# A change to a kernel

A Trainium2 kernel in Tile for eight cores. Each change is traced through the code before it is run; then its result is given, and at the end why.

## The inputs

From the reference program:

~~~python
kernel_name = 'mk_flamingo_gated_d1_seqx_r8_df9345'
~~~

The reference program's inputs, by name, type and shape, before any split over the cores:

~~~text
x: bfloat16 [8, 256, 128]
ctx_1024: bfloat16 [8, 256, 128]
g_xattn: bfloat16 [1]
g_ffn: bfloat16 [1]
L0_xattn_Wq: bfloat16 [128, 128]
L0_xattn_bq: bfloat16 [128]
L0_xattn_Wk: bfloat16 [128, 128]
L0_xattn_bk: bfloat16 [128]
L0_xattn_Wv: bfloat16 [128, 128]
L0_xattn_bv: bfloat16 [128]
L0_xattn_Er: bfloat16 [256, 8]
L0_ffn_gate_w: bfloat16 [15, 128]
L0_ffn_fc1_w: bfloat16 [15, 256, 128]
L0_ffn_fc1_b: bfloat16 [15, 256]
L0_ffn_geglu_mult: bfloat16 [15, 128]
L0_ffn_fc2_w: bfloat16 [15, 128, 128]
L0_ffn_fc2_b: bfloat16 [15, 128]
L0_ffn_s_fc1_w: bfloat16 [512, 128]
L0_ffn_s_fc1_b: bfloat16 [512]
L0_ffn_s_geglu_mult: bfloat16 [256]
L0_ffn_s_fc2_w: bfloat16 [128, 256]
L0_ffn_s_fc2_b: bfloat16 [128]
~~~

## The kernel

This version passes the check below. Lines that stand in the diff are not repeated here, as marked.

~~~python
# ... lines 1 to 365 stand in the diff
~~~

## The check

Each version is built for the chip and then run in the instruction-level simulator with its race detector on. The run must end, and the outputs must be finite and agree with the reference within bounds. A version can fail by a data race, a semaphore race, a deadlock, NaN or inf, wrong values, a read of memory that it has not written, or a refusal by the build. The simulator fills memory that was never written with NaN and refuses most reads of bytes that still belong to an earlier tile. Tile gives a tile its slot at its first write; tiles of one tag take their slots in the order in which the code first writes them, while other ready work may be reordered; a deadlock over slots is found when the kernel is built.

## Change 1, to the kernel above

~~~diff
--- before.py
+++ after.py
@@ -1,365 +1,383 @@
 import numpy as np
 import concourse.bass as bass
-import concourse.tile as tile
 from concourse import mybir
 BF = mybir.dt.bfloat16
 F32 = mybir.dt.float32
+U32 = mybir.dt.uint32
 ACT = mybir.ActivationFunctionType
 ALU = mybir.AluOpType
-PSUM = bass.MemoryType.PSUM
 C0 = 132
 IPW = 516
 BIG = -1.0e30
 SCALE = 8.0 ** -0.5
+ALL8 = ("core_a", "core_b", "hbm")
 def input_shard_spec():
-    return {
-        "x": (("core_a", "core_b", "hbm"), None, None),
-        "ctx_1024": (("core_a", "core_b", "hbm"), None, None),
-    }
+    return {"x": (ALL8, None, None), "ctx_1024": (ALL8, None, None)}
 def _consts():
     import ml_dtypes
     p = np.arange(128)
     ipad = (np.arange(IPW)[None, :] == p[:, None] + C0).astype(np.float32)
     mask1 = np.repeat((p[:, None] // 8 == np.arange(16)[None, :]).astype(np.float32)[:, :, None], 32, 2)
     m4 = ((p[:, None] % 32) // 8 == np.arange(4)[None, :]).astype(np.float32)
-    pp = p[:, None, None, None]
-    sel = (pp == 8 * np.arange(16)[None, :, None, None] + np.arange(8)[None, None, None, :]) * np.ones((1, 1, 4, 1))
-    caus = np.where(np.arange(128)[None, :] > p[:, None], BIG, 0.0).astype(np.float32)
-    c = lambda a: np.ascontiguousarray(a.reshape(128, -1)).astype(ml_dtypes.bfloat16)
-    return c(ipad), np.concatenate([c(caus), c(m4), c(mask1), c(sel)], 1)
+    causal = np.where(np.arange(384)[None, :] - np.arange(32)[:, None] >= 256, BIG, 0.0)
+    causal = np.repeat(causal[:, None, :], 3, 1)
+    c = lambda a: np.ascontiguousarray(a.reshape(a.shape[0], -1)).astype(ml_dtypes.bfloat16)
+    return c(ipad), np.concatenate([c(m4), c(mask1)], 1), c(causal)
 def kernel(tc, ins, outs):
     nc = tc.nc
-    ipad_np, cst_np = _consts()
+    ipad_np, cst_np, cau_np = _consts()
     ipad_d = nc.inline_tensor(ipad_np, name="ipad_c")
     cst_d = nc.inline_tensor(cst_np, name="cst_c")
+    cau_d = nc.inline_tensor(cau_np, name="cau_c")
     out = outs[0]
-    x_d = ins["x"]
-    ctx_d = ins["ctx_1024"]
+    def order(later, earlier, why):
+        tc.add_manual_dep(later.ins, earlier.ins.name, mybir.DependencyInfo(
+            mybir.DependencyClass.NoSync, mybir.DependencyReason.DATA), reason=why)
     with (
         tc.sbuf_pool(name="sb", bufs=1) as sb,
-        tc.sbuf_pool(name="wk", bufs=2) as wk,
+        tc.sbuf_pool(name="wk", bufs=3) as wk,
+        tc.psum_pool(name="ps", bufs=2) as ps,
     ):
-        nc.scalar.preload_act_table_set("natural_log_exp_and_others")
+        pre1 = nc.scalar.preload_act_table_set("natural_log_exp_and_others")
         x_sb = sb.tile([128, 2, 128], BF, name="x_sb")
-        nc.sync.dma_start(x_sb[:], x_d[0].rearrange("(b p) d -> p b d", p=128))
+        ctx_sb = sb.tile([128, 2, 128], BF, name="ctx_sb")
         ipad = sb.tile([128, IPW], BF, name="ipad")
+        wqkv = sb.tile([128, 3, 128], BF, name="wqkv")
+        wq2 = sb.tile([128, 128], BF, name="wq2")
+        bk = sb.tile([128, 1], BF, name="bk")
+        er = sb.tile([128, 2, 8], BF, name="er")
+        cst = sb.tile([128, 516], BF, name="cst")
+        ErS = sb.tile([128, 3, 384], BF, name="ErS")
+        gx = sb.tile([128, 2], BF, name="gx")
+        bv_bc = sb.tile([128, 128], BF, name="bv_bc")
+        w1n = sb.tile([128, 17, 2, 128], BF, name="w1n")
+        w2n = sb.tile([128, 17, 128], BF, name="w2n")
+        mu = sb.tile([17, 128], BF, name="mu")
+        gwn = sb.tile([16, 128], BF, name="gwn")
+        fb = sb.tile([128, 128], BF, name="fb")
+        w1T = sb.tile([128, 17, 2, 128], BF, name="w1T")
+        w2T = sb.tile([128, 17, 128], BF, name="w2T")
+        nc.sync.dma_start(x_sb[:], ins["x"][0].rearrange("(p b) d -> p b d", b=2))
         nc.scalar.dma_start(ipad[:], ipad_d[:, :])
-        wqkv = sb.tile([128, 3, 128], BF, name="wqkv")
         nc.sync.dma_start(wqkv[:, 0, :], ins["L0_xattn_Wq"][:, :])
-        bqk = sb.tile([128, 2], BF, name="bqk")
-        with nc.allow_non_contiguous_dma(reason="bias column"):
-            nc.scalar.dma_start(bqk[:, 0:1], ins["L0_xattn_bq"][:].rearrange("(p o) -> p o", o=1))
-            nc.scalar.dma_start(bqk[:, 1:2], ins["L0_xattn_bk"][:].rearrange("(p o) -> p o", o=1))
-        ctx_sb = sb.tile([128, 2, 128], BF, name="ctx_sb")
-        nc.sync.dma_start(ctx_sb[:], ctx_d[0].rearrange("(b p) d -> p b d", p=128))
-        nc.scalar.dma_start(wqkv[:, 1, :], ins["L0_xattn_Wk"][:, :])
-        nc.scalar.dma_start(wqkv[:, 2, :], ins["L0_xattn_Wv"][:, :])
-        er = sb.tile([128, 2, 8], BF, name="er")
+        with nc.allow_non_contiguous_dma(reason="bias columns"):
+            nc.scalar.dma_start(wq2[:, 127:128], ins["L0_xattn_bq"][:].rearrange("(p o) -> p o", o=1))
+        nc.sync.dma_start(ctx_sb[:], ins["ctx_1024"][0].rearrange("(p b) d -> p b d", b=2))
+        nc.scalar.dma_start(cst[:], cst_d[:, :])
         nc.sync.dma_start(er[:], ins["L0_xattn_Er"][:, :].rearrange("(b p) d -> p b d", p=128))
-        NCST = 128 + 4 + 512 + 512
-        cst = sb.tile([128, NCST], BF, name="cst")
-        nc.sync.dma_start(cst[:], cst_d[:, :])
-        gx = sb.tile([128, 2], BF, name="gx")
-        nc.scalar.dma_start(gx[:, 0:1], ins["g_xattn"][:].partition_broadcast(128))
-        nc.scalar.dma_start(gx[:, 1:2], ins["g_ffn"][:].partition_broadcast(128))
-        bv_bc = sb.tile([128, 128], BF, name="bv_bc")
-        nc.sync.dma_start(bv_bc[:], ins["L0_xattn_bv"][:].partition_broadcast(128))
-        w1n = sb.tile([128, 17, 2, 128], BF, name="w1n")
+        nc.sync.dma_start(wqkv[:, 1, :], ins["L0_xattn_Wk"][:, :])
+        with nc.allow_non_contiguous_dma(reason="bias columns"):
+            nc.sync.dma_start(bk[:], ins["L0_xattn_bk"][:].rearrange("(p o) -> p o", o=1))
+        nc.sync.dma_start(ErS[96:128, :, :].rearrange("p a b -> p (a b)"), cau_d[:, :])
+        nc.sync.dma_start(wqkv[:, 2, :], ins["L0_xattn_Wv"][:, :])
         sfc1 = ins["L0_ffn_s_fc1_w"][:, :].rearrange("(t u p) d -> p u t d", t=2, u=2)
-        nc.sync.dma_start(w1n[:, 0, :, :], sfc1[:, 0])
-        nc.sync.dma_start(w1n[:, 1, :, :], sfc1[:, 1])
         fc1 = ins["L0_ffn_fc1_w"][:, :, :].rearrange("e (t p) d -> p e t d", t=2)
-        w2n = sb.tile([128, 17, 128], BF, name="w2n")
-        sm = sb.tile([51, 128], BF, name="sm")
-        gwn = sb.tile([16, 128], BF, name="gwn")
-        nc.sync.dma_start(sm[0:4, :], ins["L0_ffn_s_fc1_b"][:].rearrange("(t p) -> t p", p=128))
-        nc.sync.dma_start(sm[4:34, :], ins["L0_ffn_fc1_b"][:, :].rearrange("e (t p) -> (e t) p", t=2))
-        nc.sync.dma_start(sm[34:36, :], ins["L0_ffn_s_geglu_mult"][:].rearrange("(t p) -> t p", p=128))
-        nc.sync.dma_start(sm[36:51, :], ins["L0_ffn_geglu_mult"][:, :])
-        nc.sync.dma_start(gwn[0:15, :], ins["L0_ffn_gate_w"][:, :])
-        fb = sb.tile([16, 128], BF, name="fb")
+        nc.sync.dma_start(gx[:, 0:1], ins["g_xattn"][:].partition_broadcast(128))
+        for u in range(2):
+            nc.sync.dma_start(w1n[:, u, :, :], sfc1[:, u])
+        for k in range(3):
+            nc.sync.dma_start(w1n[:, 2 + 5 * k:7 + 5 * k, :, :], fc1[:, 5 * k:5 * k + 5])
+            if k == 0:
+                nc.sync.dma_start(bv_bc[:], ins["L0_xattn_bv"][:].partition_broadcast(128))
+                nc.sync.dma_start(gwn[0:15, :], ins["L0_ffn_gate_w"][:, :])
+                for t in range(2):
+                    nc.sync.dma_start(
+                        w1T[127:128, 0:2, t, :],
+                        ins["L0_ffn_s_fc1_b"][256 * t:256 * t + 256].rearrange("(o u f) -> o u f", o=1, u=2))
+                nc.sync.dma_start(
+                    w1T[127:128, 2:17, :, :].rearrange("p u t f -> p (u t f)"),
+                    ins["L0_ffn_fc1_b"][:, :].rearrange("(o e) f -> o (e f)", o=1))
+        nc.sync.dma_start(mu[0:2, :], ins["L0_ffn_s_geglu_mult"][:].rearrange("(t p) -> t p", p=128))
+        nc.sync.dma_start(mu[2:17, :], ins["L0_ffn_geglu_mult"][:, :])
+        nc.sync.dma_start(w2n[:, 0:2, :], ins["L0_ffn_s_fc2_w"][:, :].rearrange("d (u f) -> d u f", u=2))
+        nc.sync.dma_start(w2n[:, 2:17, :], ins["L0_ffn_fc2_w"][:, :, :].rearrange("e d f -> d e f"))
         nc.sync.dma_start(fb[0:15, :], ins["L0_ffn_fc2_b"][:, :])
         nc.sync.dma_start(fb[15:16, :], ins["L0_ffn_s_fc2_b"][:].rearrange("(o d) -> o d", o=1))
-        for k in range(3):
-            nc.sync.dma_start(w1n[:, 2 + 5 * k:7 + 5 * k, :, :], fc1[:, 5 * k:5 * k + 5])
-        nc.scalar.dma_start(w2n[:, 0:2, :], ins["L0_ffn_s_fc2_w"][:, :].rearrange("d (u f) -> d u f", u=2))
-        nc.sync.dma_start(w2n[:, 2:17, :], ins["L0_ffn_fc2_w"][:, :, :].rearrange("e d f -> d e f"))
-        caus = cst[:, 0:128]
-        m4 = cst[:, 128:132]
-        mask1 = cst[:, 132:644].rearrange("p (h i) -> p h i", i=32)
-        sel = cst[:, 644:1156].rearrange("p (h m) -> p h m", m=32)
+        nc.sync.dma_start(gx[:, 1:2], ins["g_ffn"][:].partition_broadcast(128))
         ident = ipad[:, C0:C0 + 128]
+        m4 = cst[:, 0:4]
+        mask1 = cst[:, 4:516].rearrange("p (h i) -> p h i", i=32)
+        def zero(eng, t):
+            eng.memset(t.bitcast(U32), 0)
         eps = sb.tile([128, 1], F32, name="eps")
         nc.vector.memset(eps[:], 1e-5)
-        tg = sb.tile([128, 2], F32, name="tg")
-        gab = sb.tile([128, 2], F32, name="gab")
-        gsg = sb.tile([128, 2], F32, name="gsg")
-        nc.vector.tensor_scalar(gsg[:], gx[:], 0.0, 2.0, ALU.is_ge, ALU.mult)
-        nc.vector.tensor_scalar(gsg[:], gsg[:], -1.0, None, ALU.add)
-        nc.vector.tensor_tensor(gab[:], gx[:], gsg[:], ALU.mult)
-        nc.scalar.activation(gab[:], gab[:], ACT.Exp, scale=-2.0)
-        gden = sb.tile([128, 2], F32, name="gden")
-        nc.vector.tensor_scalar(gden[:], gab[:], 1.0, None, ALU.add)
-        nc.vector.reciprocal(gden[:], gden[:])
-        nc.vector.tensor_scalar(gab[:], gab[:], -1.0, 1.0, ALU.mult, ALU.add)
-        nc.vector.tensor_tensor(gab[:], gab[:], gden[:], ALU.mult)
-        nc.vector.tensor_tensor(tg[:], gab[:], gsg[:], ALU.mult)
-        def layernorm(src, dst):
-            st = wk.tile([128, 6], F32, name="st")
-            mv = wk.tile([128, 2], F32, name="mv")
-            rs = wk.tile([128, 1], F32, name="rs")
-            nc.vector.bn_stats(st[:], src)
-            nc.vector.bn_aggr(mv[:], st[:])
-            nc.scalar.activation(rs[:], mv[:, 1:2], ACT.Ln, bias=eps[:])
-            nc.scalar.activation(rs[:], rs[:], ACT.Exp, scale=-0.5)
-            nc.vector.tensor_scalar(dst, src, mv[:, 0:1], rs[:], ALU.subtract, ALU.mult)
-        w1T = sb.tile([128, 17, 2, 128], BF, name="w1T")
-        w2T = sb.tile([128, 17, 128], BF, name="w2T")
         xh = sb.tile([128, 2, 128], BF, name="xh")
-        x1 = sb.tile([128, 2, 128], F32, name="x1")
+        nc.vector.memset(xh[:, :, 127:128], 1.0)
+        erz = sb.tile([128, 2, 544], BF, name="erz")
+        zero(nc.vector, erz[:].rearrange("p a b -> p (a b)"))
+        zero(nc.vector, ErS[0:96, :, :].rearrange("p a b -> p (a b)"))
+        xT = sb.tile([128, 264], BF, name="xT")
+        zero(nc.vector, xT[:, 256:264])
         V1 = sb.tile([128, 2, 16, 9], BF, name="V1")
         nc.gpsimd.memset(V1[:, :, :, 8:9], 1.0)
-        ErS = sb.tile([128, 4, 384], BF, name="ErS")
-        nc.gpsimd.memset(ErS[:], 0.0)
-        erz = sb.tile([128, 2, 544], BF, name="erz")
-        nc.gpsimd.memset(erz[:], 0.0)
+        xh2 = sb.tile([128, 2, 128], BF, name="xh2")
+        nc.gpsimd.memset(xh2[:, :, 127:128], 1.0)
+        comb = sb.tile([128, 2, 128], BF, name="comb")
+        nc.gpsimd.memset(comb[:], 0.0)
+        nc.gpsimd.memset(comb[:, :, 15:16], 1.0)
+        nc.gpsimd.memset(fb[:], 0.0)
         W1 = [sb.tile([128, 16, 32], BF, name=f"W1_{i}") for i in range(8)]
-        W2 = [sb.tile([128, 16, 8, 4], BF, name=f"W2_{i}") for i in range(2)]
-        PT = [sb.tile([128, 16, 128], BF, name=f"PT_{i}") for i in range(3)]
+        W2 = [sb.tile([128, 16, 11, 4], BF, name=f"W2_{i}") for i in range(2)]
+        PTa = sb.tile([128, 16, 256], BF, name="PTa")
+        PTb = sb.tile([128, 16, 128], BF, name="PTb")
         qT = sb.tile([128, 256], BF, name="qT")
         kT = sb.tile([128, 256], BF, name="kT")
-        xT = sb.tile([128, 256], BF, name="xT")
         cT = sb.tile([128, 256], BF, name="cT")
         wT = sb.tile([128, 3, 128], BF, name="wT")
+        wqR = sb.tile([128, 16, 4, 8], BF, name="wqR")
+        x1 = sb.tile([128, 2, 128], F32, name="x1")
         xb = sb.tile([128, 2, 128], F32, name="xb")
-        with (
-            tc.psum_pool(name="ps_s", bufs=2) as ps_s,
-            tc.psum_pool(name="ps_m", bufs=2) as ps_m,
-            tc.psum_pool(name="ps_r", bufs=1) as ps_r,
-        ):
-            for b in range(2):
-                layernorm(x_sb[:, b, :], xh[:, b, :])
-            nc.vector.memset(xh[:, :, 127:128], 1.0)
+        def layernorm(src, dst):
+            mv = wk.tile([128, 2, 2], F32, name="mv")
+            rs = wk.tile([128, 2], F32, name="rs")
+            for b in range(2):
+                st = wk.tile([128, 6], F32, name="st")
+                nc.vector.bn_stats(st[:], src[:, b, :])
+                nc.vector.bn_aggr(mv[:, b, :], st[:])
+            nc.scalar.activation(rs[:], mv[:, :, 1], ACT.Ln, bias=eps[:])
+            last = nc.scalar.activation(rs[:], rs[:], ACT.Exp, scale=-0.5)
+            for b in range(2):
+                nc.vector.tensor_scalar(dst[:, b, 0:127], src[:, b, 0:127], mv[:, b, 0:1], rs[:, b:b + 1],
+                                        ALU.subtract, ALU.mult)
+            return last
+        def mtile(shape, dt, name):
+            return ps.tile(shape, dt, name=name, tag="m")
+        for b in range(2):
+            nc.vector.tensor_copy(
+                erz[:, b, :].rearrange("p (i c) -> p i c", c=136)[:, :, 0:128].rearrange(
+                    "p i (s e) -> p i s e", e=32)[:, :, 0:3, 0:8],
+                er[:, b, :].unsqueeze(1).unsqueeze(1).to_broadcast([128, 4, 3, 8]))
+        layernorm(x_sb, xh)
+        nc.vector.tensor_scalar(wq2[:, 0:127], wqkv[:, 0, 0:127], wqkv[:, 0, 127:128], None, ALU.subtract)
+        tq = mtile([128, 128], BF, "tq")
+        nc.tensor.transpose(tq[:], wq2[:], ident)
+        nc.scalar.copy(wqR[:], tq[:].rearrange("p (h d) -> p h d", d=8).unsqueeze(2).to_broadcast([128, 16, 4, 8]))
+        nc.vector.tensor_copy(wT[:, 0, :], tq[:])
+        t1 = mtile([128, 2, 128], BF, "t1")
+        for b in range(2):
+            nc.tensor.transpose(t1[:, b, :], xh[:, b, :], ident)
+        nc.vector.tensor_copy(xT[:, 0:256].rearrange("d (p b) -> d b p", b=2), t1[:])
+        q_ps = mtile([128, 256], F32, "q_ps")
+        nc.tensor.matmul(q_ps[:], wT[:, 0, :], xT[:, 0:256], start=True, stop=True)
+        nc.vector.tensor_copy(qT[:], q_ps[:])
+        for f in range(2):
+            nc.gpsimd.tensor_copy(W2[f][96:128], ident[96:128, 96:100].unsqueeze(1).unsqueeze(1).to_broadcast([32, 16, 11, 4]))
+        def build_w2(f):
+            xv = xT[:, 132 * f:132 * f + 132].rearrange("p (k s i) -> p k s i", s=3, i=4)
+            for hb in range(2):
+                rp = ps.tile([128, 8, 11, 4], F32, name="rp", tag="r")
+                for h in range(8):
+                    for s in range(3):
+                        nc.tensor.matmul(rp[32 * s:32 * s + 32, h, :, :],
+                                         wqR[:, 8 * hb + h, :, :].rearrange("p a b -> p (a b)"),
+                                         xv[:, :, s, :], start=True, stop=True)
+                nc.vector.tensor_tensor(
+                    W2[f][0:96, 8 * hb:8 * hb + 8, :, :], rp[0:96],
+                    m4[0:96].unsqueeze(1).unsqueeze(1).to_broadcast([96, 8, 11, 4]), ALU.mult)
+        def build_w1(ic):
+            nc.vector.tensor_tensor(
+                W1[ic][:], qT[:, 32 * ic:32 * ic + 32].unsqueeze(1).to_broadcast([128, 16, 32]), mask1, ALU.mult)
+        build_w2(0)
+        build_w1(0)
+        build_w1(1)
+        tk = mtile([128, 2, 128], BF, "tk")
+        for i in range(2):
+            nc.tensor.transpose(tk[:, i, :], wqkv[:, 1 + i, :], ident)
+        nc.scalar.copy(wT[:, 1:3, :], tk[:])
+        t2 = mtile([128, 2, 128], BF, "t2")
+        for b in range(2):
+            nc.tensor.transpose(t2[:, b, :], ctx_sb[:, b, :], ident)
+        nc.scalar.copy(cT[:].rearrange("d (p b) -> d b p", b=2), t2[:])
+        bk32 = sb.tile([128, 1], F32, name="bk32")
+        nc.gpsimd.tensor_copy(bk32[:], bk[:])
+        k_ps = mtile([128, 256], F32, "k_ps")
+        nc.tensor.matmul(k_ps[:], wT[:, 1, :], cT[:], start=True, stop=True)
+        nc.scalar.activation(kT[:], k_ps[:], ACT.Identity, bias=bk32[:])
+        e_ps = mtile([128, 384], F32, "e_ps")
+        n = 0
+        for b in range(2):
+            for i in range(4):
+                st_c = C0 - 128 * b - i
+                nc.tensor.matmul(
+                    e_ps[:], erz[:, b, 128 * i:128 * i + 128],
+                    ipad[:, st_c:st_c + 384], start=(n == 0), stop=(n == 7))
+                n += 1
+        for s in range(3):
+            nc.scalar.copy(ErS[32 * s:32 * s + 32, s, :], e_ps[32 * s:32 * s + 32, :])
+        v_ps = mtile([128, 2, 128], F32, "v_ps")
+        for b in range(2):
+            nc.tensor.matmul(v_ps[:, b, :], cT[:, 128 * b:128 * b + 128], wT[:, 2, :], start=True, stop=True)
+        nc.scalar.copy(V1[:, :, :, 0:8], v_ps[:].rearrange("p b (h d) -> p b h d", d=8))
+        def score_bank(S, ic, jb):
+            nc.tensor.matmul(S, kT[:, 128 * jb:128 * jb + 128], W1[ic][:], start=True, stop=False,
+                             skip_group_check=True)
+            for gi in range(8):
+                g = 8 * ic + gi
+                s, slot = g % 3, g // 3
+                c0 = 255 - 4 * g + 128 * jb
+                nc.tensor.matmul(S[:, :, 4 * gi:4 * gi + 4], ErS[:, s, c0:c0 + 128],
+                                 W2[slot // 11][:, :, slot % 11, :], start=False,
+                                 stop=(gi == 7), skip_group_check=True)
+        def scores(icp, jb):
+            S = ps.tile([128, 2, 16, 32], F32, name="S", tag="S")
+            for u in range(2):
+                score_bank(S[:, u, :, :], 2 * icp + u, jb)
+            pt, i0 = (PTa, 64 * icp) if jb == 0 else (PTb, 64 * icp - 128)
+            return nc.scalar.activation(
+                pt[:, :, i0:i0 + 64].rearrange("p h (u i) -> p u h i", u=2), S[:], ACT.Exp, scale=SCALE)
+        scores(0, 0)
+        build_w2(1)
+        for icp in (1, 2, 3):
+            build_w1(2 * icp)
+            build_w1(2 * icp + 1)
+        for icp, jb in ((1, 0), (2, 0), (3, 0), (2, 1), (3, 1)):
+            scores(icp, jb)
+        tg = sb.tile([128, 2], F32, name="tg")
+        ta = sb.tile([128, 2], F32, name="ta")
+        tb = sb.tile([128, 2], F32, name="tb")
+        tsg = sb.tile([128, 2], F32, name="tsg")
+        nc.scalar.activation(ta[:], gx[:], ACT.Abs)
+        nc.scalar.activation(tsg[:], gx[:], ACT.Sign)
+        nc.scalar.activation(ta[:], ta[:], ACT.Exp, scale=-2.0)
+        nc.vector.tensor_scalar(tb[:], ta[:], 1.0, None, ALU.add)
+        nc.vector.reciprocal(tb[:], tb[:])
+        nc.vector.tensor_scalar(ta[:], ta[:], -1.0, 1.0, ALU.mult, ALU.add)
+        nc.vector.tensor_tensor(ta[:], ta[:], tb[:], ALU.mult)
+        nc.vector.tensor_tensor(tg[:], ta[:], tsg[:], ALU.mult)
+        nc.vector.scalar_tensor_tensor(
+            xb[:], bv_bc[:].unsqueeze(1).to_broadcast([128, 2, 128]), tg[:, 0:1], x_sb[:], ALU.mult, ALU.add)
+        w1s = sb.tile([128, 17, 2, 128], BF, name="w1s")
+        for u0, u1 in ((0, 2), (2, 7), (7, 12), (12, 17)):
+            nc.gpsimd.tensor_tensor(w1s[:, u0:u1], w1n[:, u0:u1],
+                                    w1n[:, u0:u1, :, 127:128].to_broadcast([128, u1 - u0, 2, 128]), ALU.subtract)
+        gws = sb.tile([16, 128], BF, name="gws")
+        nc.gpsimd.tensor_tensor(gws[0:15, :], gwn[0:15, :], gwn[0:15, 127:128].to_broadcast([15, 128]), ALU.subtract)
+        muT = sb.tile([128, 17], BF, name="muT")
+        gT = sb.tile([128, 16], BF, name="gT")
+        tm = mtile([128, 64], BF, "tm")
+        nc.tensor.transpose(tm[:, 0:17], mu[:], ident[0:17, 0:17])
+        nc.tensor.transpose(tm[:, 32:47], gws[0:15, :], ident[0:15, 0:15])
+        nc.vector.tensor_copy(muT[:], tm[:, 0:17])
+        nc.vector.tensor_copy(gT[:, 0:15], tm[:, 32:47])
+        def tr_w2(u0, u1):
+            t = ps.tile([128, 8, 128], BF, name="tw", tag="r")
+            for u in range(u0, u1):
+                nc.tensor.transpose(t[:, u - u0, :], w2n[:, u, :], ident)
+            nc.vector.tensor_tensor(w2T[:, u0:u1, :], t[:, 0:u1 - u0, :],
+                                    muT[:, u0:u1].unsqueeze(2).to_broadcast([128, u1 - u0, 128]), ALU.mult)
+        def tr_w1(u0, u1):
+            t = ps.tile([128, 8, 128], BF, name="tw", tag="r")
+            for u in range(u0, u1):
+                for k in range(2):
+                    nc.tensor.transpose(t[:, 2 * (u - u0) + k, :], w1s[:, u, k, :], ident)
+            nc.vector.tensor_copy(w1T[0:127, u0:u1, :, :].rearrange("p u t f -> p (u t) f"), t[0:127, 0:2 * (u1 - u0), :])
+        tr_w1(0, 3)
+        tr_w1(3, 7)
+        tr_w2(0, 8)
+        tr_w1(7, 11)
+        tr_w1(11, 14)
+        tr_w2(8, 16)
+        tr_w1(14, 17)
+        tr_w2(16, 17)
+        def weighted_values():
+            O = mtile([128, 2, 16, 9], F32, "O")
+            first = True
+            for b in range(2):
+                for h in range(16):
+                    nc.tensor.matmul(O[:, b, h, :], PTa[:, h, :].rearrange("j (p b) -> j b p", b=2)[:, b, :],
+                                     V1[:, 0, h, :], start=first, stop=False, skip_group_check=True)
+                    first = False
+            for b in range(2):
+                for h in range(16):
+                    nc.tensor.matmul(O[64:128, b, h, :], PTb[:, h, :].rearrange("j (p b) -> j b p", b=2)[:, b, :],
+                                     V1[:, 1, h, :], start=False, stop=True, skip_group_check=True)
+            rec = wk.tile([128, 2, 16], F32, name="rec")
+            nc.vector.reciprocal(rec[:], O[:, :, :, 8])
+            at = wk.tile([128, 2, 16, 8], F32, name="at")
             nc.vector.scalar_tensor_tensor(
-                xb[:], bv_bc[:].unsqueeze(1).to_broadcast([128, 2, 128]), tg[:, 0:1], x_sb[:], ALU.mult, ALU.add)
-            wq2 = sb.tile([128, 128], BF, name="wq2")
-            nc.vector.tensor_scalar(wq2[:, 0:127], wqkv[:, 0, 0:127], wqkv[:, 0, 127:128], None, ALU.subtract)
-            nc.vector.tensor_copy(wq2[:, 127:128], bqk[:, 0:1])
-            t0 = ps_m.tile([128, 2, 2, 128], BF, name="t0", tag="m")
-            nc.tensor.transpose(t0[:, 0, 0, :], wq2[:], ident)
-            nc.tensor.transpose(t0[:, 0, 1, :], wqkv[:, 1, :], ident)
-            nc.tensor.transpose(t0[:, 1, 0, :], wqkv[:, 2, :], ident)
-            nc.scalar.copy(wT[:].rearrange("p a b -> p (a b)"), t0[:].rearrange("p a c b -> p (a c b)")[:, 0:384])
-            t1 = ps_m.tile([128, 256], BF, name="t1", tag="m")
-            for b in range(2):
-                nc.tensor.transpose(t1[:, 128 * b:128 * b + 128], xh[:, b, :], ident)
-            nc.vector.tensor_copy(xT[:], t1[:])
-            t2 = ps_m.tile([128, 256], BF, name="t2", tag="m")
-            for b in range(2):
-                nc.tensor.transpose(t2[:, 128 * b:128 * b + 128], ctx_sb[:, b, :], ident)
-            nc.scalar.copy(cT[:], t2[:])
-            q_ps = ps_m.tile([128, 256], F32, name="q_ps", tag="m")
-            nc.tensor.matmul(q_ps[:], wT[:, 0, :], xT[:], start=True, stop=True)
-            nc.vector.tensor_copy(qT[:], q_ps[:])
-            k_ps = ps_m.tile([128, 256], F32, name="k_ps", tag="m")
-            nc.tensor.matmul(k_ps[:], wT[:, 1, :], cT[:], start=True, stop=True)
-            bk32 = sb.tile([128, 1], F32, name="bk32")
-            nc.vector.tensor_copy(bk32[:], bqk[:, 1:2])
-            nc.scalar.activation(kT[:], k_ps[:], ACT.Identity, bias=bk32[:])
-            v_ps = ps_m.tile([128, 2, 128], F32, name="v_ps", tag="m")
-            for b in range(2):
-                nc.tensor.matmul(v_ps[:, b, :], cT[:, 128 * b:128 * b + 128], wT[:, 2, :], start=True, stop=True)
-            for b in range(2):
-                nc.scalar.copy(V1[:, b, :, 0:8], v_ps[:, b, :].rearrange("p (h d) -> p h d", d=8))
-            for b in range(2):
-                nc.vector.tensor_copy(
-                    erz[:, b, :].rearrange("p (i c) -> p i c", c=136)[:, :, 0:128].rearrange(
-                        "p i (s e) -> p i s e", e=32)[:, :, :, 0:8],
-                    er[:, b, :].unsqueeze(1).unsqueeze(1).to_broadcast([128, 4, 4, 8]))
-            e_ps = ps_m.tile([128, 384], F32, name="e_ps", tag="m")
-            n = 0
-            for b in range(2):
-                for i in range(4):
-                    st_c = C0 - 128 * b - i
-                    nc.tensor.matmul(
-                        e_ps[:], erz[:, b, 128 * i:128 * i + 128],
-                        ipad[:, st_c:st_c + 384], start=(n == 0), stop=(n == 7))
-                    n += 1
-            for s in range(4):
-                nc.scalar.copy(ErS[32 * s:32 * s + 32, s, :], e_ps[32 * s:32 * s + 32, :])
-            rp = [ps_r.tile([128, 8, 16, 4], F32, name=f"rp{i}") for i in range(2)]
-            qv = qT[:].rearrange("p (k s i) -> p k s i", s=4, i=4)
-            for h in range(16):
-                for s in range(4):
-                    nc.tensor.matmul(
-                        rp[h // 8][32 * s:32 * s + 32, h % 8, :, :],
-                        sel[:, h, :],
-                        qv[:, :, s, :], start=True, stop=True)
-            def build_w1(ic):
-                nc.vector.tensor_tensor(
-                    W1[ic][:], qT[:, 32 * ic:32 * ic + 32].unsqueeze(1).to_broadcast([128, 16, 32]), mask1, ALU.mult)
-            build_w1(0)
-            for half in range(2):
-                for hb in range(2):
-                    nc.vector.tensor_tensor(
-                        W2[half][:, 8 * hb:8 * hb + 8, :, :], rp[hb][:, :, 8 * half:8 * half + 8, :],
-                        m4.unsqueeze(1).unsqueeze(1).to_broadcast([128, 8, 8, 4]), ALU.mult)
-                if half == 0:
-                    build_w1(1)
-            for ic in range(2, 8):
-                build_w1(ic)
-            def score_bank(S, ic, jb):
-                diag = (ic // 4) == jb
-                nc.tensor.matmul(S, kT[:, 128 * jb:128 * jb + 128], W1[ic][:], start=True, stop=False,
-                                 skip_group_check=True)
-                if diag:
-                    i0 = 32 * (ic % 4)
-                    nc.tensor.matmul(S, caus, ident[:, i0:i0 + 32].unsqueeze(1).to_broadcast([128, 16, 32]),
-                                     start=False, stop=False, skip_group_check=True)
-                for k in range(2):
-                    for s in range(4):
-                        i0 = 32 * ic + 16 * k + 4 * s
-                        c0 = 255 - i0 + 128 * jb
-                        nc.tensor.matmul(S[:, :, 16 * k + 4 * s:16 * k + 4 * s + 4], ErS[:, s, c0:c0 + 128],
-                                         W2[ic // 4][:, :, (2 * ic + k) % 8, :], start=False,
-                                         stop=(k == 1 and s == 3), skip_group_check=True)
-            def scores(icp, jb, pt):
-                S = ps_s.tile([128, 2, 16, 32], F32, name="S")
-                for u in range(2):
-                    score_bank(S[:, u, :, :], 2 * icp + u, jb)
-                i0 = (64 * icp) % 128
-                nc.scalar.activation(
-                    pt[:, :, i0:i0 + 64].rearrange("p h (u i) -> p u h i", u=2), S[:], ACT.Exp, scale=SCALE)
-            for icp, jb, p in ((0, 0, 0), (1, 0, 0), (2, 0, 1), (3, 0, 1), (2, 1, 2), (3, 1, 2)):
-                scores(icp, jb, PT[p])
-            for ib in range(2):
-                O = ps_m.tile([128, 16, 9], F32, name="O", tag="m")
-                for h in range(16):
-                    if ib == 0:
-                        nc.tensor.matmul(O[:, h, :], PT[0][:, h, :], V1[:, 0, h, :], start=True, stop=True)
-                    else:
-                        nc.tensor.matmul(O[:, h, :], PT[1][:, h, :], V1[:, 0, h, :], start=True, stop=False)
-                        nc.tensor.matmul(O[:, h, :], PT[2][:, h, :], V1[:, 1, h, :], start=False, stop=True)
-                rec = wk.tile([128, 16], F32, name="rec")
-                nc.vector.reciprocal(rec[:], O[:, :, 8])
-                at = wk.tile([128, 128], F32, name="at")
-                nc.vector.scalar_tensor_tensor(
-                    at[:].rearrange("p (h d) -> p h d", d=8), O[:, :, 0:8], tg[:, 0:1],
-                    rec[:].unsqueeze(2).to_broadcast([128, 16, 8]), ALU.mult, ALU.mult)
-                nc.vector.tensor_tensor(x1[:, ib, :], at[:], xb[:, ib, :], ALU.add)
-        with tc.psum_pool(name="ps_t", bufs=2) as ps_t:
-            bt = sb.tile([128, 51], BF, name="bt")
-            tb_ = ps_t.tile([128, 64], BF, name="tb_")
-            nc.tensor.transpose(tb_[:, 0:51], sm[:], ident[0:51, 0:51])
-            nc.scalar.copy(bt[:], tb_[:, 0:51])
-            w1s = sb.tile([128, 17, 2, 128], BF, name="w1s")
-            bsh = bt[:, 0:4].rearrange("p (t u) -> p u t", t=2)
-            for u0, u1, bias in ((0, 2, bsh), (2, 7, bt[:, 4:14].rearrange("p (u t) -> p u t", t=2)),
-                                 (7, 12, bt[:, 14:24].rearrange("p (u t) -> p u t", t=2)),
-                                 (12, 17, bt[:, 24:34].rearrange("p (u t) -> p u t", t=2))):
-                n = u1 - u0
-                nc.gpsimd.tensor_tensor(
-                    w1s[:, u0:u1, :, 0:127], w1n[:, u0:u1, :, 0:127],
-                    w1n[:, u0:u1, :, 127:128].to_broadcast([128, n, 2, 127]), ALU.subtract)
-                nc.gpsimd.tensor_copy(w1s[:, u0:u1, :, 127], bias)
-                nc.gpsimd.tensor_tensor(
-                    w1s[:, u0:u1, 0, :], w1s[:, u0:u1, 0, :],
-                    bt[:, 34 + u0:34 + u1].unsqueeze(2).to_broadcast([128, n, 128]), ALU.mult)
-            gws = sb.tile([16, 128], BF, name="gws")
-            nc.vector.tensor_scalar(gws[0:15, 0:127], gwn[0:15, 0:127], gwn[0:15, 127:128], None, ALU.subtract)
-            nc.vector.memset(gws[0:15, 127:128], 0.0)
-            gT = sb.tile([128, 16], BF, name="gT")
-            tg_ = ps_t.tile([128, 64], BF, name="tg_", tag="tb_")
-            nc.tensor.transpose(tg_[:, 0:15], gws[0:15, :], ident[0:15, 0:15])
-            nc.scalar.copy(gT[:, 0:15], tg_[:, 0:15])
-            def tr_group(dst, srcs):
-                t = ps_t.tile([128, 8, 128], BF, name="tw")
-                for i, s_ in enumerate(srcs):
-                    nc.tensor.transpose(t[:, i, :], s_, ident)
-                nc.vector.tensor_copy(dst, t[:, 0:len(srcs), :])
-            w2f = w2T[:]
-            for u0 in range(0, 17, 8):
-                u1 = min(17, u0 + 8)
-                tr_group(w2f[:, u0:u1, :], [w2n[:, u, :] for u in range(u0, u1)])
-            w1f = w1T[:].rearrange("p u t f -> p (u t) f")
-            for u0 in range(0, 34, 8):
-                u1 = min(34, u0 + 8)
-                tr_group(w1f[:, u0:u1, :], [w1s[:, u // 2, u % 2, :] for u in range(u0, u1)])
-            xh2 = sb.tile([128, 2, 128], BF, name="xh2")
-            x2T = sb.tile([128, 256], BF, name="x2T")
-            for b in range(2):
-                layernorm(x1[:, b, :], xh2[:, b, :])
-            nc.vector.memset(xh2[:, :, 127:128], 1.0)
-            t3 = ps_t.tile([128, 256], BF, name="t3", tag="tb_")
+                at[:], O[:, :, :, 0:8], tg[:, 0:1],
+                rec[:].unsqueeze(3).to_broadcast([128, 2, 16, 8]), ALU.mult, ALU.mult)
+            nc.vector.tensor_tensor(x1[:], at[:].rearrange("p b h d -> p b (h d)"), xb[:], ALU.add)
+        x2T = sb.tile([128, 256], BF, name="x2T")
+        combT = sb.tile([128, 256], BF, name="combT")
+        mine = sb.tile([128, 2, 128], BF, name="mine")
+        def moe():
+            layernorm(x1, xh2)
+            t3 = mtile([128, 256], BF, "t3")
             for b in range(2):
                 nc.tensor.transpose(t3[:, 128 * b:128 * b + 128], xh2[:, b, :], ident)
             nc.vector.tensor_copy(x2T[:], t3[:])
-            lg = ps_t.tile([128, 2, 16], F32, name="lg", tag="tb_")
+            lg = mtile([128, 2, 16], F32, "lg")
             for b in range(2):
                 nc.tensor.matmul(lg[:, b, 0:15], x2T[:, 128 * b:128 * b + 128], gT[:, 0:15], start=True, stop=True)
-            comb = sb.tile([128, 2, 16], BF, name="comb")
-            nc.gpsimd.memset(comb[:, :, 15:16], 1.0)
-            combT = sb.tile([16, 256], BF, name="combT")
-            tcm = ps_t.tile([16, 256], BF, name="tcm", tag="tb_")
-            for b in range(2):
-                mx = wk.tile([128, 8], F32, name="mx")
-                nmx = wk.tile([128, 1], F32, name="nmx")
-                ex = wk.tile([128, 15], F32, name="ex")
-                em = wk.tile([128, 15], F32, name="em")
-                sa = wk.tile([128, 1], F32, name="sa")
-                st3 = wk.tile([128, 1], F32, name="st3")
-                nc.vector.max(mx[:], lg[:, b, 0:15])
-                nc.vector.tensor_scalar(nmx[:], mx[:, 0:1], -1.0, None, ALU.mult)
-                nc.scalar.activation(ex[:], lg[:, b, 0:15], ACT.Exp, bias=nmx[:], accum_out=sa[:])
-                nc.vector.scalar_tensor_tensor(em[:], lg[:, b, 0:15], mx[:, 2:3], ex[:], ALU.is_ge, ALU.mult,
-                                               accum_out=st3[:])
-                nc.vector.scalar_tensor_tensor(st3[:], sa[:], 1e-20, st3[:], ALU.mult, ALU.add)
-                nc.vector.reciprocal(st3[:], st3[:])
-                nc.vector.tensor_scalar(comb[:, b, 0:15], em[:], st3[:], None, ALU.mult)
+            mx = wk.tile([128, 2, 8], F32, name="mx")
+            nmx = wk.tile([128, 2], F32, name="nmx")
+            ex = wk.tile([128, 2, 15], F32, name="ex")
+            em = wk.tile([128, 2, 15], F32, name="em")
+            sa = wk.tile([128, 2], F32, name="sa")
+            st3 = wk.tile([128, 2], F32, name="st3")
+            for b in range(2):
+                nc.vector.max(mx[:, b, :], lg[:, b, 0:15])
+            nc.vector.tensor_scalar(nmx[:], mx[:, :, 0], -1.0, None, ALU.mult)
+            for b in range(2):
+                last = nc.scalar.activation(ex[:, b, :], lg[:, b, 0:15], ACT.Exp, bias=nmx[:, b:b + 1],
+                                            accum_out=sa[:, b:b + 1])
+            pre2 = nc.scalar.preload_act_table_set("gelu_and_others")
+            order(pre2, last, "gelu tables after the last exp")
+            for b in range(2):
+                nc.vector.scalar_tensor_tensor(em[:, b, :], lg[:, b, 0:15], mx[:, b, 2:3], ex[:, b, :],
+                                               ALU.is_ge, ALU.mult, accum_out=st3[:, b:b + 1])
+            nc.vector.scalar_tensor_tensor(st3[:], sa[:], 1e-20, st3[:], ALU.mult, ALU.add)
+            nc.vector.reciprocal(st3[:], st3[:])
+            nc.vector.tensor_tensor(comb[:, :, 0:15], em[:], st3[:].unsqueeze(2).to_broadcast([128, 2, 15]), ALU.mult)
+            tcm = mtile([128, 256], BF, "tcm")
+            for b in range(2):
                 nc.tensor.transpose(tcm[:, 128 * b:128 * b + 128], comb[:, b, :], ident)
             nc.vector.tensor_copy(combT[:], tcm[:])
-        nc.scalar.preload_act_table_set("gelu_and_others")
-        with (
-            tc.psum_pool(name="ps_y", bufs=1) as ps_y,
-            tc.psum_pool(name="ps_x", bufs=2) as ps_x,
-        ):
-            y = [ps_y.tile([128, 128], F32, name=f"y{b}") for b in range(2)]
-            for b in range(2):
-                nc.tensor.matmul(y[b][:], combT[:, 128 * b:128 * b + 128], fb[:], start=True, stop=False,
-                                 skip_group_check=True)
+            y = mtile([128, 2, 128], F32, "y")
             groups = [(0, 1)] + [(2 + 2 * i, 3 + 2 * i) for i in range(7)] + [(16,)]
             for gi, us in enumerate(groups):
                 n = len(us)
-                X = ps_x.tile([128, 2, 256], F32, name="X")
-                G = ps_x.tile([128, 2, 256], F32, name="G")
+                S = ps.tile([128, 2, 2, 256], F32, name="XG", tag="S")
+                G, X = S[:, 0], S[:, 1]
                 for i, u in enumerate(us):
                     nc.tensor.matmul(G[:, i, :], w1T[:, u, 1, :], x2T[:], start=True, stop=True)
                 for i, u in enumerate(us):
                     nc.tensor.matmul(X[:, i, :], w1T[:, u, 0, :], x2T[:], start=True, stop=True)
                 ge = wk.tile([128, 2, 256], BF, name="ge")
-                nc.scalar.activation(ge[:, 0:n, :], G[:, 0:n, :], ACT.Gelu)
+                g_i = nc.scalar.activation(ge[:, 0:n, :], G[:, 0:n, :], ACT.Gelu)
+                if gi == 0:
+                    order(g_i, pre2, "gelu after its tables")
                 a = wk.tile([128, 2, 256], BF, name="a")
                 if us[0] >= 2:
-                    B = ps_x.tile([128, 2, 256], F32, name="B", bufs=1)
+                    B = ps.tile([128, 2, 256], F32, name="B", tag="r")
                     for i, u in enumerate(us):
-                        nc.tensor.matmul(B[:, i, :], ident[0:16, u - 2:u - 1].to_broadcast([16, 128]), combT[:],
+                        nc.tensor.matmul(B[:, i, :], ident[:, u - 2:u - 1].to_broadcast([128, 128]), combT[:],
                                          start=True, stop=True)
-                    gc = wk.tile([128, 2, 256], BF, name="gc")
-                    nc.vector.tensor_tensor(gc[:, 0:n, :], ge[:, 0:n, :], B[:, 0:n, :], ALU.mult)
-                    nc.vector.tensor_tensor(a[:, 0:n, :], gc[:, 0:n, :], X[:, 0:n, :], ALU.mult)
+                    xc = wk.tile([128, 2, 256], BF, name="xc")
+                    if gi < 2:
+                        nc.vector.tensor_tensor(xc[:, 0:n, :], X[:, 0:n, :], ge[:, 0:n, :], ALU.mult)
+                        nc.vector.tensor_tensor(a[:, 0:n, :], xc[:, 0:n, :], B[:, 0:n, :], ALU.mult)
+                    else:
+                        nc.vector.tensor_tensor(xc[:, 0:n, :], X[:, 0:n, :], B[:, 0:n, :], ALU.mult)
+                        nc.vector.tensor_tensor(a[:, 0:n, :], xc[:, 0:n, :], ge[:, 0:n, :], ALU.mult)
                 else:
                     nc.vector.tensor_tensor(a[:, 0:n, :], ge[:, 0:n, :], X[:, 0:n, :], ALU.mult)
                 for i, u in enumerate(us):
                     for b in range(2):
-                        nc.tensor.matmul(y[b][:], a[:, i, 128 * b:128 * b + 128], w2T[:, u, :], start=False,
-                                         stop=(u == 16), skip_group_check=True)
-            mine = sb.tile([128, 256], BF, name="mine")
-            for b in range(2):
-                nc.vector.scalar_tensor_tensor(mine[:, 128 * b:128 * b + 128], y[b][:], tg[:, 1:2], x1[:, b, :],
-                                               ALU.mult, ALU.add)
+                        nc.tensor.matmul(y[:, b, :], a[:, i, 128 * b:128 * b + 128], w2T[:, u, :],
+                                         start=(u == 0 and b == 0), stop=(u == 16), skip_group_check=True)
+                if gi == 0:
+                    for b in range(2):
+                        nc.tensor.matmul(y[:, b, :], combT[:, 128 * b:128 * b + 128], fb[:], start=False, stop=False,
+                                         skip_group_check=True)
+            nc.vector.scalar_tensor_tensor(mine[:], y[:], tg[:, 1:2], x1[:], ALU.mult, ALU.add)
+        weighted_values()
+        moe()
         every = sb.tile([128, 8, 256], BF, name="every")
         with tc.collective(replica_groups=[list(range(8))], shared_outs=[every[:]], sems=1) as cc:
             (recv,) = cc.sems
-            inc = cc.remote_dma_broadcast_einops(every[:], mine[:], remote_sem=recv, repeat="R p f -> S p R f")
+            inc = cc.remote_dma_broadcast_einops(every[:], mine[:].rearrange("p b d -> p (b d)"), remote_sem=recv,
+                                                 repeat="R p f -> S p R f")
             cc.wait_inc(recv, inc, acquire=[every[:]])
-        nc.sync.dma_start(out[:, :, :].rearrange("r (b p) d -> p r b d", p=128), every[:].rearrange("p r (b d) -> p r b d", d=128))
+        nc.sync.dma_start(out[:, :, :].rearrange("r (p b) d -> p r (b d)", b=2), every[:])
~~~

### Trace

1. Hunks in order.
 - Constants: `causal` [32,3,384] becomes `cau_d`; `cst` shrinks to 516 columns; `sel` and `caus` go.
 - Pools: `wk` goes to `bufs=3`; one PSUM pool `ps` holds tags `m`, `r`, `S`.
 - Loads: tokens map as `(p b)`; DMAs fill `ErS[96:128]`, `wq2[:, 127:128]`, `w1T[127:128]`, `mu`, and `fb[0:16]` inside a taller `fb`.
 - Memsets: `erz`, `ErS[0:96]`, `xT[:, 256:264]`, `comb`, `fb`.
 - Attention: groups of three with `wqR`, `W2` of 11 slots, masking in rows 96..127, `PTa`/`PTb`, one `O`.
 - FFN: `mu` folded into `w2T`, biases as row 127 of `w1T`, 128-row `combT`, `y` in one bank, new multiply order; new output layout.

2. PSUM space. `S` is 2*16*32*4 = 4096 bytes, two banks, times two buffers: 4 banks. `m` is at most 384*4 = 1536 bytes, two banks in all. `r` is at most 2048 bytes (`tw`, `B`), two banks. 4+2+2 = 8 banks, exactly the PSUM size. Large SBUF tiles (`w1n`, `w1s`, `w1T` at 8704 bytes each, `PTa` 8192, `W1` 8192) are far below the limit.

3. Slot order. Tag `m` runs tq, t1, q_ps, tk, t2, k_ps, e_ps, v_ps, tm, O, t3, lg, tcm, y. Does an early tile wait on a later one? `lg` is last read by `em`, before `tcm`; `y` needs only an older slot, and no `m` tile follows it. In the loop `XG` and `B` each have two buffers and no read needs a later tile. No slot cycle appears.

4. Query grouping. For g = 0, s=0, slot=0, c0=255. For g=32, s=2, slot=10, still `W2[0]`. For g=63, s=0, slot=21, `W2[1]` slot 10. `xv` for f=1 reads `xT` 132..263, and 256..263 are zeroed. `rp` is 8*11*4*4 = 1408 bytes, one bank; only `rp[0:96]` is read and s=0,1,2 write those rows. This closes.

5. Relative term. `erz` holds data at 136i+32s+e with s<3, so window 128i gives row 32s+8i+e; the previous block ends at 136(i-1)+71, below 128i for i up to 3. `ipad` starts run from 1 to 132 and 132+384 = 516 stays inside. Row 32s+8i+e holds Er[c-i]; at c=255-4g+j the index is 255-query+j, as before.

6. Mask. `W2[f][96:128]` takes `ident[96:128, 96:100]`, so row 96+r selects query r. `causal` is BIG where c-r >= 256, that is 255-4g+j-r >= 256, or j > 4g+r. Correct. `ErS[0:96]` memset and the `ErS[96:128]` DMA name disjoint rows, so neither erases the other.

7. Accumulation in `O`. 2*16*9*4 = 1152 bytes, one bank. Only the first matmul has `start=first`; it writes 128 partitions, and the Trainium skill (PSUM page) says that clears the whole bank over the written quadrants, after which clear bits overwrite. The other 31 `PTa` products overwrite disjoint columns; the `PTb` products then add on rows 64..127. `PTb` index i-128 = 2p+b maps to row 64+p. This is right. `y` uses the same idiom: u=0, b=0 starts, and the `fb` product follows on the same bytes.

8. FFN weights. `tr_w1` covers 0-3, 3-7, 7-11, 11-14, 14-17; at most 8 blocks of `t`. It writes `w1T[0:127]`; row 127 is written by DMA in (u,t,f) order, matching `sfc1` and `fc1`. `xh2[:, :, 127:128]` is 1, so biases enter. The multiplier moves from X to `w2T` per f, an equal product. `mu` has 2+15 = 17 rows, all loaded before its transpose.

9. `fb`. Who writes it last before the `combT` product? In code order the loads come first: `nc.sync.dma_start(fb[0:15, :], ins["L0_ffn_fc2_b"][:, :])` and `nc.sync.dma_start(fb[15:16, :], ...)`. Later comes `nc.gpsimd.memset(fb[:], 0.0)`, over all 128 partitions. Tile keeps the write-after-write order, so the memset waits for both DMAs and then zeros rows 0..15. No later line refills `fb`. The product `combT` by `fb` adds zero, and both fc2 biases vanish. There is no race; the values stay finite. Size depends on the drawn biases and on `tg[:, 1:2]`, which the printed lines do not show: zero biases would hide this.

10. `comb`. Does its memset have the same fault? `nc.gpsimd.memset(comb[:], 0.0)` and the column of ones precede the write of `comb[:, :, 0:15]`, so no. Rows 16 and up of `combT` are zero, and `ident[:, u - 2:u - 1]` selects row u-2. This closes.

11. Expert product. `G, X = S[:, 0], S[:, 1]` is PSUM, and `B` is `ps.tile(..., tag="r")`, also PSUM. For gi=0 the operands are `ge` and `X`. For gi=1 they are `X` with `ge`, then `xc` with `B`: one PSUM input each. For gi=2 to 8 the line is `nc.vector.tensor_tensor(xc[:, 0:n, :], X[:, 0:n, :], B[:, 0:n, :], ALU.mult)`, with two PSUM tensor inputs. The Trainium skill (PSUM page) says a VectorE instruction may take at most one; given two, the second reads as zeros with no error. On that rule `xc` is zero for units 4 to 16, and thirteen of fifteen experts contribute nothing. Whether the build refuses or the simulator models it is not printed.

12. Other VectorE reads. `at` takes `O` with SBUF `rec`; `w2T` takes `t` with SBUF `muT`; `mine` takes `y` with SBUF `x1`; `em` takes `lg` with SBUF `ex`. All have one PSUM tensor. GpSimd touches only SBUF tiles (`w1n`, `gwn`, `bk`, `ident`).

13. Output. `every[:]` is stored through `r (p b) d -> p r (b d)`, which matches `mine` as p, (b d), and the collective is otherwise as before.

14. Weighing. Space, slots, masking and accumulation close. Two faults remain, both finite: the bias rows in `fb` are erased in code order on every schedule, and the two-PSUM multiply zeros most expert terms by the hardware rule. A refusal of the second operand would come earlier, but the rule as stated reports no error. The forecast is wrong values; a pass would need small or zero fc2 biases together with a simulator that reads both PSUM inputs.

Verdict before the run: it gives wrong values (chance of passing: 33 in 100).

### Result

The version was refused by the build.

~~~text
AssertionError: tensor_tensor: in0 and in1 cannot both be in PSUM; an instruction reads at most one non-scalar input from PSUM (copy one to SBUF first)
~~~

## Trying a fix

Step 11 found the refused line: `in0` is `X`, a slice of the tag `S` tile, and `in1` is `B`, tag `r`. The order already used for `gi < 2` reads one PSUM tensor per multiply. Step 9's erased `fb` rows also need their memset before both loads.

~~~diff
--- before.py
+++ after.py
@@ -92,4 +92,5 @@
         nc.sync.dma_start(w2n[:, 0:2, :], ins["L0_ffn_s_fc2_w"][:, :].rearrange("d (u f) -> d u f", u=2))
         nc.sync.dma_start(w2n[:, 2:17, :], ins["L0_ffn_fc2_w"][:, :, :].rearrange("e d f -> d e f"))
+        nc.gpsimd.memset(fb[:], 0.0)
         nc.sync.dma_start(fb[0:15, :], ins["L0_ffn_fc2_b"][:, :])
         nc.sync.dma_start(fb[15:16, :], ins["L0_ffn_s_fc2_b"][:].rearrange("(o d) -> o d", o=1))
@@ -116,5 +117,4 @@
         nc.gpsimd.memset(comb[:], 0.0)
         nc.gpsimd.memset(comb[:, :, 15:16], 1.0)
-        nc.gpsimd.memset(fb[:], 0.0)
         W1 = [sb.tile([128, 16, 32], BF, name=f"W1_{i}") for i in range(8)]
         W2 = [sb.tile([128, 16, 11, 4], BF, name=f"W2_{i}") for i in range(2)]
@@ -356,10 +356,6 @@
                                          start=True, stop=True)
                     xc = wk.tile([128, 2, 256], BF, name="xc")
-                    if gi < 2:
-                        nc.vector.tensor_tensor(xc[:, 0:n, :], X[:, 0:n, :], ge[:, 0:n, :], ALU.mult)
-                        nc.vector.tensor_tensor(a[:, 0:n, :], xc[:, 0:n, :], B[:, 0:n, :], ALU.mult)
-                    else:
-                        nc.vector.tensor_tensor(xc[:, 0:n, :], X[:, 0:n, :], B[:, 0:n, :], ALU.mult)
-                        nc.vector.tensor_tensor(a[:, 0:n, :], xc[:, 0:n, :], ge[:, 0:n, :], ALU.mult)
+                    nc.vector.tensor_tensor(xc[:, 0:n, :], X[:, 0:n, :], ge[:, 0:n, :], ALU.mult)
+                    nc.vector.tensor_tensor(a[:, 0:n, :], xc[:, 0:n, :], B[:, 0:n, :], ALU.mult)
                 else:
                     nc.vector.tensor_tensor(a[:, 0:n, :], ge[:, 0:n, :], X[:, 0:n, :], ALU.mult)
~~~

Each expert multiply now has one PSUM input, `X` or `B`, beside an SBUF tile, and no buffer is added. Both `fb` loads follow the memset, so rows 0..15 keep the biases and rows 16..127 stay zero. The product rounds to bf16 once in between, as it did for `gi` 1. The remaining risk is a fault past the refused line, in the rest of the expert loop, in slots or in the accumulation into `y`; a pass is likely. Chance of passing: 80 in 100.

The patched version passed the check.

The pass confirms that the build accepts the expert loop and that outputs agree; the patched version was not run on a chip. The patch cures the refusal. It gives up one part of the change, multiplying `X` by `B` before `ge` is needed from group 2 on; copying `B` to SBUF first was another way. The moved `fb` memset was never run alone, so its effect is not proven separately.

## Why change 1 failed

The rule comes from the message: one instruction reads at most one non-scalar input from PSUM. The Trainium skill (PSUM page) gives the same limit for VectorE but describes a silent zero; the builder asserts instead.

Before the change, `gc` took `ge` and `B`, and `a` took `gc` and `X`, so an SBUF tile stood in each product.

For `fb` the rule is program order: a later memset over the same bytes waits for the loads, then erases them.

On a chip. The build refuses this version, so no program exists and nothing reaches a chip.

The trace in hindsight. Step 11 found the line, counted units 4 to 16 rightly and left open whether the build refuses. Step 14 then ranked wrong values above a refusal, because the page speaks of no error. An operand's memory is known when the instruction is built, and the check counts a refusal as a failure. A refusal, if there was one, had to come before any value existed; that ordering was available beforehand, though the assertion itself was not printed.

Step 9's fault follows from the printed order, but the refusal hid it, so its effect was not run. In the patched version the memset stands directly before the first load of `fb`. Steps 2 to 8, 10, 12 and 13 hold on recount.

To carry over. When a change gives a VectorE instruction other tensor inputs, as reordering a chain of multiplies does, name the memory of both tensor inputs in every branch; two in PSUM break the operand rule, and the builder refuses `tensor_tensor` in that form.
